# A change to a kernel

A Trainium2 kernel in Tile for eight cores. Each change is traced through the code before it is run; then its result is given, and at the end why.

## The inputs

From the reference program:

~~~python
kernel_name = 'mk_seq_postln_d1_jaxref_r4_3b8f8a'
~~~

The reference program's inputs, by name, type and shape, before any split over the cores:

~~~text
L0_attn_hidden_states: bfloat16 [8, 512, 512]
L0_attn_in_proj_w: bfloat16 [2048, 512]
L0_attn_conv_w: bfloat16 [1024, 4]
L0_attn_conv_b: bfloat16 [1024]
L0_attn_x_proj_w: bfloat16 [64, 1024]
L0_attn_dt_proj_w: bfloat16 [1024, 32]
L0_attn_dt_proj_b: bfloat16 [1024]
L0_attn_A_log: bfloat16 [1024, 16]
L0_attn_D: bfloat16 [1024]
L0_attn_out_proj_w: bfloat16 [512, 1024]
L0_ffn_gate_w: bfloat16 [8, 512]
L0_ffn_expert_w: bfloat16 [8, 512, 512]
L0_ffn_expert_b: bfloat16 [8, 512]
~~~

## The kernel

This version passes the check below.

~~~python
from concourse import mybir
import concourse.bass as bass
F32 = mybir.dt.float32
BF = mybir.dt.bfloat16
FH = mybir.dt.float16
AF = mybir.ActivationFunctionType
ALU = mybir.AluOpType
AX = ("core_a", "core_b", "hbm")
T = 128
NCH = 4
M = 8
NS = 16
NG = NCH * M * 4
NPE = 8
def input_shard_spec():
    return {
        "L0_attn_hidden_states": (AX, None, None),
        "L0_ffn_expert_w": (AX, None, None),
        "L0_attn_out_proj_w": (None, AX),
    }
def kernel(tc, ins, outs):
    nc = tc.nc
    PS = bass.MemoryType.PSUM
    g = {k.split("_", 2)[2] if k.startswith("L0_attn") or k.startswith("L0_ffn") else k: v for k, v in ins.items()}
    hid, w_in, conv_w, conv_b = g["hidden_states"], g["in_proj_w"], g["conv_w"], g["conv_b"]
    w_x, w_dt, b_dt, A_log, D_, w_o = g["x_proj_w"], g["dt_proj_w"], g["dt_proj_b"], g["A_log"], g["D"], g["out_proj_w"]
    gate_w, ew, eb = g["gate_w"], g["expert_w"], g["expert_b"]
    out = outs[0]
    groups = [list(range(8))]
    NPM = 4
    from contextlib import ExitStack
    with ExitStack() as st:
        pool = lambda name, bufs, **k: st.enter_context(tc.tile_pool(name=name, bufs=bufs, **k))
        cst = pool("cst", 1)
        stg = pool("stg", 2)
        wk = pool("wk", 2)
        wk1 = pool("wk1", 1)
        wk3 = pool("wk3", 3)
        dr = pool("dr", 2, space=bass.MemoryType.DRAM)
        pA = pool("pA", 1, space=PS)
        pB = pool("pB", 7 - 1 - NPM, space=PS)
        pY = pool("pY", 1, space=PS)
        pM = pool("pM", NPM, space=PS)
        st.enter_context(tc.manual_schedule(engines=None))
        x_sb = cst.tile([128, NCH, 512], BF, name="x_sb")
        ident = cst.tile([128, 128], BF, name="ident")
        identh = cst.tile([128, 128], FH, name="identh")
        ones = cst.tile([128, T], BF, name="ones")
        cw16 = cst.tile([128, M, 5], BF, name="cw16")
        cw = cst.tile([128, M, 5], F32, name="cw")
        smallw = wk3.tile([128, 2048], BF, name="h")
        xpn = smallw[:, 0:1024]
        dtn = smallw[:, 1024:2048].rearrange("p (m k) -> p m k", m=M)
        al = cst.tile([128, M, NS], BF, name="al")
        A32 = cst.tile([128, M, NS], F32, name="A32")
        D16 = cst.tile([128, M], BF, name="D16")
        gwn = wk3.tile([128, 512], BF, name="te")
        ebp = cst.tile([128, 512], BF, name="ebp")
        bias1 = cst.tile([128, 1], F32, name="bias1")
        g16 = cst.tile([128, 128], BF, name="g16")
        wT = cst.tile([128, 4, 2048], BF, name="wT")
        wall = cst.tile([128, 8, 5, 512], BF, name="wall")
        Dw = cst.tile([128, M, 5, 128], BF, name="Dw")
        DA = cst.tile([128, M, NPE, 128], BF, name="DA")
        DD = cst.tile([128, M, 128], BF, name="DD")
        xpT = cst.tile([128, M, 128], BF, name="xpT")
        dtT = cst.tile([128, 1024], BF, name="dtT")
        gwT = cst.tile([128, 4, 128], BF, name="gwT")
        xin = cst.tile([128, M, 3 + T], FH, name="xin")
        hl = cst.tile([128, M, NS], BF, name="hl")
        NDA = 8
        dAb = [cst.tile([128, 4, T], F32, name=f"dA{i}") for i in range(NDA)]
        wxs = stg.tile([128, 8, 512], BF, name="stg")
        wzs = stg.tile([128, 8, 512], BF, name="stg")
        nc.sync.dma_start(out=x_sb[:, 0, :], in_=hid[0, 0:128, :])
        def ld_wx(i):
            nc.sync.dma_start(out=wxs[:, 2 * i:2 * i + 2, :], in_=w_in[256 * i:256 * i + 256, :].rearrange("(m p) k -> p m k", p=128))
        ld_wx(0)
        nc.sync.dma_start(out=cw16[:, :, 0:4], in_=conv_w[:, :].rearrange("(m p) k -> p m k", p=128))
        nc.sync.dma_start(out=cw16[:, :, 4:5], in_=conv_b[:].rearrange("(m p o) -> p m o", p=128, o=1))
        ld_wx(1)
        ld_wx(2)
        nc.sync.dma_start(out=al[:], in_=A_log[:, :].rearrange("(m p) n -> p m n", p=128))
        ld_wx(3)
        nc.gpsimd.memset(ident[:], 1.0)
        nc.gpsimd.affine_select(out=ident[:], in_=ident[:], pattern=[[-1, 128]], compare_op=ALU.is_equal, fill=0.0, base=0, channel_multiplier=1)
        nc.gpsimd.memset(bias1[:], 1.0)
        nc.gpsimd.affine_select(out=bias1[:], in_=bias1[:], pattern=[[0, 1]], compare_op=ALU.is_equal, fill=0.0, base=-32, channel_multiplier=1)
        nc.vector.memset(smallw[:], 0.0)
        nc.vector.memset(ones[:], 1.0)
        nc.vector.memset(gwn[:], 0.0)
        nc.vector.memset(ebp[:], 0.0)
        nc.vector.memset(g16[:], 0.0)
        for i in range(NDA):
            nc.vector.memset(dAb[i][:, :, 0:1], 0.0)
        nc.sync.dma_start(out=xpn[0:32, :], in_=w_x[0:32, :])
        nc.sync.dma_start(out=xpn[64:80, :], in_=w_x[48:64, :])
        nc.sync.dma_start(out=xpn[96:112, :], in_=w_x[32:48, :])
        nc.sync.dma_start(out=dtn[:, :, 0:32], in_=w_dt[:, :].rearrange("(m p) k -> p m k", p=128))
        nc.sync.dma_start(out=dtn[:, :, 32:33], in_=b_dt[:].rearrange("(m p o) -> p m o", p=128, o=1))
        for i in range(2):
            nc.sync.dma_start(out=wzs[:, 4 * i:4 * i + 4, :], in_=w_in[1024 + 512 * i:1536 + 512 * i, :].rearrange("(m p) k -> p m k", p=128))
        nc.sync.dma_start(out=D16[:], in_=D_[:].rearrange("(m p) -> p m", p=128))
        nc.sync.dma_start(out=x_sb[:, 1:4, :], in_=hid[0, 128:512, :].rearrange("(c p) k -> p c k", p=128))
        nc.sync.dma_start(out=gwn[0:8, :], in_=gate_w[:, :])
        alt = [0]
        only = {"p": None}
        def pmt(dt=F32, shape=(4, 128)):
            if only["p"]:
                p, nm = only["p"]
                return p.tile([128, *shape], dt, name=nm)
            if wide[0]:
                alt[0] = (alt[0] + 1) % 7
                p, nm = [(pM, "pm"), (pB, "pb"), (pM, "pm"), (pA, "pa"), (pM, "pm"), (pB, "pb"), (pM, "pm")][alt[0]]
                return p.tile([128, *shape], dt, name=nm)
            return pM.tile([128, *shape], dt, name="pm")
        wide = [True]
        def acopy(d, s):
            nc.scalar.copy(d, s)
        def vcopy(d, s):
            nc.vector.tensor_copy(d, s)
        def transpose4(dst, srcs, ev, dt=BF):
            p = pmt(dt)
            for j, s in enumerate(srcs):
                nc.tensor.transpose(p[:, j, :], s, (ident if dt == BF else identh)[:])
            ev(dst, p[:])
        def load_exp_ln(sid=6):
            nc.scalar.add_instruction(mybir.InstLoadActFuncSet(name=nc.get_next_instruction_name(), act_func_set_id=sid, engine=mybir.EngineType.Activation))
        def prep_w(half, m, ev):
            src = wzs if half else wxs
            mm = half * 8 + m
            transpose4(wT[:, :, mm * 128:(mm + 1) * 128], [src[:, m, kt * 128:(kt + 1) * 128] for kt in range(4)], ev)
        def prep_Dw(hf):
            for m, k in [(m, k) for m in range(hf * 4, hf * 4 + 4) for k in range(4)] + [(m, 4) for m in range(hf * 4, hf * 4 + 4)]:
                if True:
                    nc.vector.tensor_scalar(out=Dw[:, m, k, :], in0=ident[:], scalar1=cw[:, m, k:k + 1], scalar2=None, op0=ALU.mult)
        def prep_Dw_p(sl):
            n = sl.stop - sl.start
            nc.gpsimd.tensor_tensor(out=Dw[:, sl], in0=ident[:].unsqueeze(1).unsqueeze(1).to_broadcast([128, n, 5, 128]),
                                    in1=cw16[:, sl].unsqueeze(3).to_broadcast([128, n, 5, 128]), op=ALU.mult)
        def prep_xpT(hf, ev):
            transpose4(xpT[:, hf * 4:hf * 4 + 4, :], [xpn[:, (hf * 4 + j) * 128:(hf * 4 + j + 1) * 128] for j in range(4)], ev)
        def prep_dtT(hf, ev):
            transpose4(dtT[:, hf * 512:(hf + 1) * 512].rearrange("p (j d) -> p j d", j=4), [dtn[:, hf * 4 + j, :] for j in range(4)], ev)
        def prep_DA_v(m):
            for i in range(NPE):
                n = i + 4 * (i // 4)
                nc.vector.tensor_scalar(out=DA[:, m, i, :], in0=ident[:], scalar1=A32[:, m, n:n + 1], scalar2=None, op0=ALU.mult)
        def prep_DA_p(m):
            for i in range(2):
                nc.gpsimd.tensor_tensor(out=DA[:, m, 4 * i:4 * i + 4, :], in0=ident[:].unsqueeze(1).to_broadcast([128, 4, 128]),
                                        in1=A32[:, m, 8 * i:8 * i + 4].unsqueeze(2).to_broadcast([128, 4, 128]), op=ALU.mult)
        def prep_DD():
            nc.gpsimd.tensor_tensor(out=DD[:], in0=ident[:].unsqueeze(1).to_broadcast([128, M, 128]),
                                    in1=D16[:].unsqueeze(2).to_broadcast([128, M, 128]), op=ALU.mult)
        own = {}
        def own_load():
            own["n"] = stg.tile([128, 8, 512], BF, name="stg")
            nc.sync.dma_start(out=own["n"][:, 0:4, :], in_=ew[0].rearrange("(a p) k -> p a k", p=128))
            nc.sync.dma_start(out=own["n"][:, 4, :].rearrange("p (a k) -> p a k", a=4), in_=w_o[:, :].rearrange("(a p) k -> p a k", p=128))
            nc.sync.dma_start(out=ebp[0:8, :], in_=eb[:, :])
            own["t"] = stg.tile([128, 8, 512], BF, name="stg")
        def own_T(i):
            n, t = own["n"], own["t"]
            if i < 4:
                srcs = [n[:, a, i * 128:(i + 1) * 128] for a in range(4)]
            else:
                srcs = [n[:, 4, a * 128:(a + 1) * 128] for a in range(4)]
            transpose4(t[:, i, :].rearrange("p (a o) -> p a o", a=4), srcs, vcopy)
        def own_send():
            with tc.collective(replica_groups=groups, shared_outs=[wall[:]], sems=1) as cc:
                (recv,) = cc.sems
                inc = cc.remote_dma_broadcast_einops(wall[:], own["t"][:, 0:5, :], remote_sem=recv, repeat="R p a f -> S p R a f")
                cc.wait_inc(recv, inc, acquire=[wall[:]])
        def prep_gate():
            transpose4(gwT[:], [gwn[:, kt * 128:(kt + 1) * 128] for kt in range(4)], vcopy)
        S = [dict() for _ in range(NCH)]
        def pro_xT(c, ev=acopy):
            s = S[c]
            s["xT"] = wk.tile([128, 4, T], BF, name="xT")
            transpose4(s["xT"][:], [x_sb[:, c, kt * 128:(kt + 1) * 128] for kt in range(4)], ev)
            s["xin"] = xin
            if c == 0:
                nc.gpsimd.memset(xin[:, :, 0:3], 0.0)
            else:
                nc.gpsimd.tensor_copy(xin[:, :, 0:3], xin[:, :, T:T + 3])
        def mm_w(c, p, j, m):
            for kt in range(4):
                nc.tensor.matmul(p[:, j, :], wT[:, kt, m * 128:(m + 1) * 128], S[c]["xT"][:, kt, :], start=(kt == 0), stop=(kt == 3))
        def pro_in(c, i, ev=acopy):
            s = S[c]
            hf, j = i // 4, i % 4
            if j == 0:
                s["pin"] = pmt()
            mm_w(c, s["pin"], j, i)
            if j == 3:
                ev(s["xin"][:, hf * 4:hf * 4 + 4, 3:3 + T], s["pin"][:])
        def pro_conv(c, m):
            s = S[c]
            hf, j = m // 4, m % 4
            if j == 0:
                s["pc", hf] = pmt()
            p = s["pc", hf]
            for k in range(4):
                nc.tensor.matmul(p[:, j, :], Dw[:, m, k, :], s["xin"][:, m, k:k + T], start=(k == 0), stop=False)
            nc.tensor.matmul(p[:, j, :], Dw[:, m, 4, :], ones[:], start=False, stop=True)
        def pro_z(c, i):
            s = S[c]
            hf, j = i // 4, i % 4
            if j == 0:
                s["pz", hf] = pmt()
            mm_w(c, s["pz", hf], j, 8 + i)
            if i == 0:
                s["sz"] = wk.tile([128, M, T], FH, name="sz")
            if j == 3:
                acopy(s["sz"][:, hf * 4:hf * 4 + 4, :], s["pz", hf][:])
        def silu_x(c, hf):
            s = S[c]
            if hf == 0:
                s["xc"] = wk.tile([128, M, T], FH, name="xc")
            nc.scalar.activation(s["xc"][:, hf * 4:hf * 4 + 4, :], s["pc", hf][:], AF.Silu)
        def silu_z(c):
            sz = S[c]["sz"]
            nc.scalar.activation(sz[:], sz[:], AF.Silu)
        def pro_silu(c):
            silu_x(c, 0)
            silu_x(c, 1)
            silu_z(c)
            if c == 1:
                silu_z(0)
                S[0]["zdone"] = G
            load_exp_ln()
        def pro_xp(c):
            s = S[c]
            xc = s["xc"]
            p = pmt(F32, (512,))
            s["pxp"] = p
            for m in range(M):
                nc.tensor.matmul(p[:, 0:T], xpT[:, m, :], xc[:, m, :], start=(m == 0), stop=(m == M - 1))
        def pro_xp2(c):
            s = S[c]
            xc, p = s["xc"], s["pxp"]
            for m in range(M):
                nc.tensor.matmul(p[:, T:T + NS], xc[:, m, :], xpT[:, m, 96:112], start=(m == 0), stop=(m == M - 1))
            s["dtC"] = wk.tile([128, T], BF, name="dtC")
            s["BT"] = wk.tile([128, NS], F32, name="BT")
            if c == 0:
                nc.vector.tensor_scalar(out=s["dtC"][:], in0=p[:, 0:T], scalar1=bias1[:], scalar2=None, op0=ALU.add)
                nc.vector.tensor_copy(s["BT"][:], p[:, T:T + NS])
            else:
                nc.scalar.activation(s["dtC"][:], p[:, 0:T], AF.Identity, bias=bias1[:])
                nc.scalar.copy(s["BT"][:], p[:, T:T + NS])
            cd = dr.tile([NS, T], BF, name="cd")
            nc.sync.dma_start(out=cd[:], in_=s["dtC"][64:80, :])
            s["Cb"] = wk.tile([128, NS, T], BF, name="Cb")
            nc.sync.dma_start(out=s["Cb"][:], in_=cd[:].partition_broadcast(128))
        def pro_Bd(c, q):
            s = S[c]
            if q == 0:
                s["Bd"] = wk.tile([128, NS, T], BF, name="Bd")
            s["nBd"] = q + 1
            if c == 0:
                for n in range(4 * q, 4 * q + 4):
                    nc.vector.tensor_scalar(out=s["Bd"][:, n, :], in0=ident[:], scalar1=s["BT"][:, n:n + 1], scalar2=None, op0=ALU.mult)
            else:
                nc.gpsimd.tensor_tensor(out=s["Bd"][:, 4 * q:4 * q + 4, :], in0=ident[:].unsqueeze(1).to_broadcast([128, 4, 128]),
                                        in1=s["BT"][:, 4 * q:4 * q + 4].unsqueeze(2).to_broadcast([128, 4, 128]), op=ALU.mult)
        def pro_dt(c, hf):
            s = S[c]
            if hf == 0:
                s["dl"] = wk.tile([128, M, T], BF, name="dl")
            p = pmt()
            for j in range(4):
                m = hf * 4 + j
                nc.tensor.matmul(p[:, j, :], dtT[:, m * 128:(m + 1) * 128], s["dtC"][:], start=True, stop=True)
            a = wk.tile([128, 4, T], F32, name="spa")
            nc.scalar.activation(a[:], p[:], AF.Abs)
            nc.scalar.activation(a[:], a[:], AF.Exp, scale=-1.0)
            nc.scalar.activation(a[:], a[:], AF.Ln, bias=1.0)
            s["spp", hf] = (p, a)
        def pro_sp(c, hf):
            s = S[c]
            p, a = s["spp", hf]
            sl = slice(hf * 4, hf * 4 + 4)
            nc.vector.scalar_tensor_tensor(out=s["dl"][:, sl, :], in0=p[:], scalar=0.0, in1=a[:], op0=ALU.max, op1=ALU.add)
            u = wk.tile([128, 4, T], BF, name="u")
            nc.vector.tensor_tensor(out=u[:], in0=s["dl"][:, sl, :], in1=s["xc"][:, sl, :], op=ALU.mult)
            s["u", hf] = u
            if hf == 1:
                s["uready"] = True
        def pro_u(c, hf):
            s = S[c]
            if hf == 0:
                s["uT"] = wk.tile([128, 1024], BF, name="uT")
            transpose4(s["uT"][:, hf * 512:(hf + 1) * 512].rearrange("p (j d) -> p j d", j=4), [s["u", hf][:, j, :] for j in range(4)], acopy)
        def pro_da0(c):
            s = S[c]
            e = wk1.tile([128, M, NS], F32, name="e0")
            nc.gpsimd.tensor_tensor(out=e[:], in0=A32[:], in1=s["dl"][:, :, 0:1].to_broadcast([128, M, NS]), op=ALU.mult)
            s["e0"] = e
        def pro_da0b(c):
            s = S[c]
            e = s["e0"]
            s["da0"] = wk1.tile([128, M, NS], F32, name="da0")
            nc.scalar.activation(s["da0"][:], e[:], AF.Exp)
        gt = {}
        def on_pe(G):
            return G % 4 == 0 or (G % 4 == 2 and G < 3 * 32)
        def g_pa(G):
            c, m, q = G // 32, (G // 4) % 8, G % 4
            s = S[c]
            pa = pA.tile([128, 4, T], F32, name="pa")
            for j in range(4):
                nc.tensor.matmul(pa[:, j, :], DA[:, m, 2 * q + j, :], s["dl"][:, m, :], start=True, stop=True)
            s["pa", m, q] = pa
        def g_exp(G):
            c, m, q = G // 32, (G // 4) % 8, G % 4
            dA = dAb[G % NDA]
            if on_pe(G):
                nc.scalar.activation(dA[:, :, 1:], S[c]["pa", m, q][:, :, 1:], AF.Exp)
            else:
                for j in range(4):
                    n = 4 * q + j
                    nc.scalar.activation(dA[:, j, 1:], S[c]["dl"][:, m, 1:], AF.Exp, scale=A32[:, m, n:n + 1])
        def g_pb(G):
            c, m, q = G // 32, (G // 4) % 8, G % 4
            s = S[c]
            pb = pB.tile([128, 4, T], F32, name="pb")
            nc.tensor.matmul(pb[:].rearrange("p a t -> p (a t)"), s["uT"][:, m * 128:(m + 1) * 128],
                             s["Bd"][:, 4 * q:4 * q + 4, :].rearrange("p a t -> p (a t)"), start=True, stop=(c == 0))
            if c > 0:
                nc.tensor.matmul(pb[:, :, 0], ident[:], gt[c, m][:, 4 * q:4 * q + 4], start=False, stop=True)
            s["pb", m, q] = pb
        def g_gt(c, m):
            if 0 < c < NCH:
                gt[c, m] = wk3.tile([128, NS], BF, name="gt")
                nc.gpsimd.tensor_tensor(out=gt[c, m][:], in0=S[c]["da0"][:, m, :], in1=hl[:, m, :], op=ALU.mult)
        def g_scan(G):
            c, m, q = G // 32, (G // 4) % 8, G % 4
            s = S[c]
            if q == 0:
                s["h", m] = wk3.tile([128, NS, T], BF, name="h")
            nc.vector.tensor_tensor_scan(s["h", m][:, 4 * q:4 * q + 4, :].rearrange("p a t -> p (a t)"),
                                         dAb[G % NDA][:].rearrange("p a t -> p (a t)"), s["pb", m, q][:].rearrange("p a t -> p (a t)"),
                                         0.0, ALU.mult, ALU.add)
        def g_prod(G):
            c, m, q = G // 32, (G // 4) % 8, G % 4
            s = S[c]
            h = s["h", m]
            if G >= NG - 2:
                if G == NG - 2:
                    s["pr", m, 3] = wk3.tile([128, 8, T], BF, name="pr")
                eng, sl = (nc.gpsimd, slice(0, 4)) if G == NG - 2 else (nc.vector, slice(4, 8))
                eng.tensor_tensor(out=s["pr", m, 3][:, sl, :], in0=h[:, 4 * q:4 * q + 4, :], in1=s["Cb"][:, 4 * q:4 * q + 4, :], op=ALU.mult)
                return
            pr = wk3.tile([128, 8, T], BF, name="pr")
            k = 4 * (q - 1)
            nc.gpsimd.tensor_tensor(out=pr[:], in0=h[:, k:k + 8, :], in1=s["Cb"][:, k:k + 8, :], op=ALU.mult)
            s["pr", m, q] = pr
            if q == 3 and c + 1 < NCH:
                nc.gpsimd.tensor_copy(hl[:, m, :], h[:, :, T - 1])
        def g_py(G, half):
            c, m, q = G // 32, (G // 4) % 8, G % 4
            s = S[c]
            py = py4[:, m % 4, :]
            if q == 1 and half == 0:
                nc.tensor.matmul(py, DD[:, m, :], s["xc"][:, m, :], start=True, stop=False)
            for j in range(4 * half, 4 * half + 4):
                nc.tensor.matmul(py, ident[:], s["pr", m, q][:, j, :], start=False, stop=(q == 3 and j == 7))
        def g_gate(c, m):
            s = S[c]
            if m == 0:
                s["yg"] = wk.tile([128, M, T], BF, name="yg")
            nc.vector.tensor_tensor(out=s["yg"][:, m, :], in0=py4[:, m % 4, :], in1=s["sz"][:, m, :], op=ALU.mult)
        def ln_stats(src, eps=1e-5):
            st6 = wk1.tile([128, 6], F32, name="st6")
            mv = wk1.tile([128, 2], F32, name="mv")
            rs = wk.tile([128, 2], F32, name="rs")
            ve = wk.tile([128, 2], F32, name="ve")
            nc.vector.bn_stats(st6[:], src)
            nc.vector.bn_aggr(mv[:], st6[:])
            nc.vector.tensor_scalar(out=ve[:, 0:1], in0=mv[:, 1:2], scalar1=eps, scalar2=None, op0=ALU.add)
            nc.vector.tensor_scalar(out=ve[:, 1:2], in0=mv[:, 0:1], scalar1=-1.0, scalar2=None, op0=ALU.mult)
            return rs, ve
        def ln_apply(dst, src, rsve):
            rs, ve = rsve
            nc.scalar.activation(rs[:, 0:1], ve[:, 0:1], AF.Ln)
            nc.scalar.activation(rs[:, 0:1], rs[:, 0:1], AF.Exp, scale=-0.5)
            nc.scalar.activation(rs[:, 1:2], ve[:, 1:2], AF.Copy, scale=rs[:, 0:1])
            nc.scalar.activation(dst, src, AF.Identity, bias=rs[:, 1:2], scale=rs[:, 0:1])
        def epi_out(c, i):
            s = S[c]
            if i == 0:
                s["po"] = pmt(F32, (512,)) if c < NCH - 1 else pA.tile([128, 512], F32, name="pa")
                nc.tensor.matmul(s["po"][:], ident[:], x_sb[:, c, :], start=True, stop=False)
            for m in ((0, 1), (2, 3, 4), (5, 6, 7), (5,), (6,), (7,))[i]:
                nc.tensor.matmul(s["po"][:], s["yg"][:, m, :], wall[:, m, 4, :], start=False, stop=(m == M - 1))
        def epi_ln1(c):
            s = S[c]
            s["rs1"] = ln_stats(s["po"][:])
        def epi_ln1b(c):
            s = S[c]
            s["x1"] = wk.tile([128, 512], FH, name="x1")
            ln_apply(s["x1"][:], s["po"][:], s["rs1"])
        def epi_x1T(c):
            s = S[c]
            s["x1T"] = wk.tile([128, 4, T], FH, name="x1T")
            transpose4(s["x1T"][:], [s["x1"][:, kt * 128:(kt + 1) * 128] for kt in range(4)], acopy, FH)
        def epi_gate1(c):
            s = S[c]
            p = pmt(F32, (512,))
            for kt in range(4):
                nc.tensor.matmul(p[:, 0:8], s["x1T"][:, kt, :], gwT[:, kt, 0:8], start=(kt == 0), stop=(kt == 3))
            s["plg"] = p
        def epi_gate1b(c):
            s = S[c]
            p = s["plg"]
            lg = wk1.tile([128, 8], F32, name="lg")
            nc.vector.tensor_copy(lg[:], p[:, 0:8])
            t8 = wk1.tile([128, 8], F32, name="t8")
            nc.vector.max(t8[:], lg[:])
            nm = wk1.tile([128, 1], F32, name="nm")
            nc.vector.tensor_scalar(out=nm[:], in0=t8[:, 0:1], scalar1=-1.0, scalar2=None, op0=ALU.mult)
            e8 = wk1.tile([128, 8], F32, name="e8")
            s["gate"] = (lg, t8, e8, nm)
        def epi_gate1c(c):
            lg, t8, e8, nm = S[c]["gate"]
            nc.scalar.activation(e8[:], lg[:], AF.Exp, bias=nm[:])
        def epi_gate2(c):
            s = S[c]
            lg, t8, e8, nm = s["gate"]
            ge = wk.tile([128, 8], F32, name="ge")
            sm = wk1.tile([128, 1], F32, name="sm")
            nc.vector.scalar_tensor_tensor(out=ge[:], in0=lg[:], scalar=t8[:, 1:2], in1=e8[:], op0=ALU.is_ge, op1=ALU.mult, accum_out=sm[:])
            nc.vector.reciprocal(sm[:], sm[:])
            nc.vector.tensor_scalar(out=ge[:], in0=ge[:], scalar1=sm[:], scalar2=None, op0=ALU.mult)
            s["ge"] = ge
            nc.vector.tensor_copy(g16[:, 0:8], ge[:])
        def epi_gate3(c):
            s = S[c]
            pt = pmt(BF)
            nc.tensor.transpose(pt[:, 0, :], g16[:], ident[:])
            s["gT"] = wk1.tile([128, 128], BF, name="gT")
            nc.scalar.copy(s["gT"][:], pt[:, 0, :])
        def epi_moe_mm(c, e, half=None):
            s = S[c]
            if half != 1:
                s["pe", e] = pmt(F32, (512,))
            for kt in (range(4) if half is None else range(2 * half, 2 * half + 2)):
                nc.tensor.matmul(s["pe", e][:], s["x1T"][:, kt, :], wall[:, e, kt, :], start=(kt == 0), stop=(kt == 3))
        def epi_moe_ev(c, e):
            s = S[c]
            if e in DVE_E[c]:
                if e == DVE_E[c][0]:
                    s["acc"] = wk1.tile([128, 512], FH, name="acc")
                nc.vector.scalar_tensor_tensor(out=s["acc"][:], in0=s["pe", e][:], scalar=s["ge"][:, e:e + 1],
                                               in1=(s["x1"] if e == DVE_E[c][0] else s["acc"])[:], op0=ALU.mult, op1=ALU.add)
            else:
                te = wk3.tile([128, 512], BF, name="te")
                nc.scalar.activation(te[:], s["pe", e][:], AF.Copy, scale=s["ge"][:, e:e + 1])
                s["te", e] = te
        def epi_moe_pf(c, alone=False):
            s = S[c]
            s["pf"] = pmt(F32, (512,))
            nc.tensor.matmul(s["pf"][:], s["gT"][:], ebp[:], start=True, stop=alone)
        def epi_moe_acc(c, e):
            s = S[c]
            if e == 7:
                nc.tensor.matmul(s["pf"][:], identh[:], s["acc"][:], start=False, stop=True)
            elif e not in DVE_E[c]:
                nc.tensor.matmul(s["pf"][:], ident[:], s["te", e][:], start=False, stop=False)
        def epi_fin(c):
            s = S[c]
            s["rs2"] = ln_stats(s["pf"][:])
        def epi_finb(c):
            s = S[c]
            rs = s["rs2"]
            s["res"] = wk1.tile([128, 512], BF, name="res")
            ln_apply(s["res"][:], s["pf"][:], rs)
        def epi_send(c):
            s = S[c]
            ev = stg.tile([128, 8, 512], BF, name="stg")
            with tc.collective(replica_groups=groups, shared_outs=[ev[:]], sems=1) as cc:
                (recv,) = cc.sems
                inc = cc.remote_dma_broadcast_einops(ev[:], s["res"][:], remote_sem=recv, repeat="R p f -> S p R f")
                cc.wait_inc(recv, inc, acquire=[ev[:]])
            s["ev"] = ev
        def epi_store(c):
            nc.sync.dma_start(out=out[:, c * 128:(c + 1) * 128, :].rearrange("r p f -> p r f"), in_=S[c]["ev"][:])
        def U(cost, gap, f, *a, act=0.0, ps=0, need=0, tag=None, after=()):
            def run():
                f(*a)
            run.nm = getattr(f, '__name__', '') + str(a)
            run.head = run.early = False
            ch = a[0] if a else 0
            run.act, run.ps, run.need, run.tag, run.after = act, ps, max(need, ps), tag and (ch, tag), [((ch, t), lag) for t, lag in after]
            return (cost, gap, run)
        def four(i, act=0.43):
            return dict(ps={0: 1, 3: -1}.get(i % 4, 0), act=act if i % 4 == 3 else 0.0)
        def pro_phase1(c):
            L = [U(264, 0, pro_xT, c, act=0.43, need=1)]
            L += [U(264, 2 if i == 0 else 0, pro_in, c, i, **four(i)) for i in range(8)]
            L += [U(330, 0, pro_conv, c, i, ps=int(i % 4 == 0)) for i in range(4)]
            L += [U(264, 0, pro_z, c, i, **four(i)) for i in range(8)]
            L += [U(330, 0, pro_conv, c, i, ps=int(i % 4 == 0)) for i in range(4, 8)]
            return L
        def pro_phase2(c):
            A = [U(528, 1, pro_xp, c, ps=1), U(528, 0, pro_xp2, c, act=0.3, ps=-1), U(264, 2, pro_dt, c, 0, act=1.4, ps=1), U(264, 0, pro_dt, c, 1, act=1.4, ps=1),
                 U(0, 3, pro_sp, c, 0, ps=-1), U(0, 0, pro_sp, c, 1, ps=-1), U(0, 0, pro_da0, c), U(0, 3, pro_da0b, c, act=0.2)]
            B = [U(264, 1, pro_u, c, 0, act=0.43, need=1), U(264, 0, pro_u, c, 1, act=0.43, need=1)]
            return A, B
        def weave(A, B):
            out_ = []
            na, nb = len(A), len(B)
            ib = 0
            for ia, a in enumerate(A):
                out_.append(a)
                while ib * na < (ia + 1) * nb and ib < nb:
                    out_.append(B[ib])
                    ib += 1
            return out_ + B[ib:]
        def epi_units(c):
            def ev(e):
                return U(0, 0, epi_moe_ev, c, e, act=0.0 if e in DVE_E[c] else 0.52, ps=-1, tag=f"ev{e}", after=((f"mm{e}", 1), ("g2", 1)))
            def mm(e):
                return [U(530, 0, epi_moe_mm, c, e, 0, ps=1, after=(("xt", 0),)), U(530, 0, epi_moe_mm, c, e, 1, tag=f"mm{e}")]
            L = [U(800, 0, epi_out, c, 0, ps=1), U(800, 0, epi_out, c, 1), U(800, 0, epi_out, c, 2, tag="o"),
                 U(0, 0, epi_ln1, c, tag="ls", after=(("o", 1),)), U(0, 0, epi_ln1b, c, act=0.95, ps=-1, tag="ln", after=(("ls", 1),)),
                 U(264, 0, epi_x1T, c, act=0.43, need=1, tag="xt", after=(("ln", 0),)),
                 U(100, 0, epi_gate1, c, ps=1, tag="g1", after=(("xt", 0),)), U(0, 0, epi_gate1b, c, ps=-1, tag="g1b", after=(("g1", 1),)),
                 U(0, 0, epi_gate1c, c, act=0.2, tag="g1c", after=(("g1b", 1),)), U(0, 0, epi_gate2, c, tag="g2", after=(("g1c", 0.5),)),
                 *mm(0), *mm(1),
                 U(60, 0, epi_gate3, c, act=0.15, need=1, tag="g3", after=(("g2", 1),)), U(264, 0, epi_moe_pf, c, ps=1, after=(("g3", 0.2),))]
            for e in range(8):
                L.append(ev(e))
                if e + 2 < 8:
                    L += mm(e + 2)
                if e > 0 and (e - 1) not in DVE_E[c]:
                    L.append(U(264, 0, epi_moe_acc, c, e - 1, after=((f"ev{e-1}", 0),)))
            L += [U(264, 0, epi_moe_acc, c, 7, tag="acc", after=(("ev7", 1),)), U(0, 0, epi_fin, c, tag="fs", after=(("acc", 1),)), U(0, 0, epi_finb, c, act=0.95, ps=-1, tag="fin", after=(("fs", 1),)),
                  U(0, 0, epi_send, c, tag="send", after=(("fin", 1),)), U(0, 0, epi_store, c, after=(("send", 4),))]
            for i in range(10):
                L[i][2].head = i < 7
                L[i][2].early = True
            return L
        def pro_list(c):
            L = []
            P1 = pro_phase1(c + 1) if c + 1 < NCH else []
            if c == 0:
                pw = [U(264, 0, prep_w, 1, m, vcopy, need=1) for m in range(8)]
                L += [U(264, 0, pro_dt, 0, 1, act=1.4, ps=1), ] + pw[0:3] + [U(0, 1, pro_sp, 0, 1, ps=-1), U(264, 1, pro_u, 0, 1, act=0.43, need=1)]
                L += pw[3:] + [U(0, 0, own_load)]
                L += [U(264, 1 if i == 0 else 0, pro_z, 0, i, **four(i)) for i in range(8)]
            if c + 1 == NCH:
                return L
            A, B = pro_phase2(c + 1)
            if c > 0:
                P1 = P1[:13] + [U(0, "s8", lambda: None)] + P1[13:]
            L += P1 + [U(0, "hole5" if c == 0 else "hole4", pro_silu, c + 1, ps=-2)]
            if c == 0:
                L += [U(264, 0, own_T, i, need=1) for i in range(5)] + [U(264, 0, prep_gate, need=1), U(0, 0, own_send)]
            L += A + B
            return L
        DVE_E = {0: (1, 4, 7), 1: (1, 7), 2: (1, 7), 3: (1, 3, 4, 5, 6)}
        ASC = 0.78
        DBG = True
        load_exp_ln()
        warm = pY.tile([128, 4, T], F32, name="py4")
        def warm_up(n):
            for i in range(n):
                nc.tensor.matmul(warm[:, i % 4, :], ident[:], ident[:], start=True, stop=True)
        def Dw_v(m, ks):
            for k in ks:
                nc.vector.tensor_scalar(out=Dw[:, m, k, :], in0=ident[:], scalar1=cw[:, m, k:k + 1], scalar2=None, op0=ALU.mult)
        warm_up(14)
        pro_xT(0, vcopy)
        warm_up(4)
        nc.vector.tensor_copy(cw[:, 0:4, :], cw16[:, 0:4, :])
        prep_w(0, 0, acopy)
        prep_w(0, 1, vcopy)
        Dw_v(0, range(5))
        for sl in (slice(3, 4), slice(4, 6), slice(6, 8)):
            prep_Dw_p(sl)
        pro_in(0, 0)
        pro_in(0, 1)
        prep_w(0, 2, acopy)
        prep_w(0, 3, vcopy)
        Dw_v(1, range(3))
        prep_w(0, 4, acopy)
        prep_w(0, 5, vcopy)
        Dw_v(1, range(3, 5))
        Dw_v(2, range(2))
        pro_in(0, 2)
        pro_in(0, 3)
        nc.scalar.activation(A32[:], al[:], AF.Exp)
        load_exp_ln(18)
        prep_w(0, 6, vcopy)
        prep_w(0, 7, vcopy)
        Dw_v(2, range(2, 5))
        pro_in(0, 4)
        pro_in(0, 5)
        for m in range(2):
            pro_conv(0, m)
        pro_in(0, 6)
        pro_in(0, 7, vcopy)
        nc.vector.tensor_scalar(out=A32[:], in0=A32[:], scalar1=-1.0, scalar2=None, op0=ALU.mult)
        for m in range(2, 4):
            prep_DA_p(m)
        prep_DD()
        for m in range(2, 4):
            pro_conv(0, m)
        silu_x(0, 0)
        prep_xpT(0, vcopy)
        prep_xpT(1, vcopy)
        for i in range(4, 8):
            pro_conv(0, i)
        silu_x(0, 1)
        load_exp_ln()
        prep_dtT(0, vcopy)
        prep_dtT(1, vcopy)
        pro_xp(0)
        pro_xp2(0)
        pro_dt(0, 0)
        pro_Bd(0, 0)
        prep_DA_v(0)
        pro_sp(0, 0)
        g_pa(0)
        pro_u(0, 0)
        pro_Bd(0, 1)
        prep_DA_v(1)
        for m in range(4, 8):
            prep_DA_p(m)
        nc.gpsimd.tensor_copy(identh[:], ident[:])
        wide[0] = False
        py4 = pY.tile([128, 4, T], F32, name="py4")
        LE = NDA - 2
        CMAX = 1000.0
        BUD = [1000.0, 750.0, 750.0, 800.0]
        npa = 0
        exp_done = {-1: 0.0, -2: 0.0}
        act_free = 0.0
        for n in range(2):
            g_exp(n)
            exp_done[n] = 0.0
            npa += 1
        g_pb(0)
        PYL = 4
        GDL = 2
        pq, eqs, gates = [], [], []
        psum = [0]
        rel = []
        res = {}
        stt = {"p": [9, 0.0], "e": [9, 0.0]}
        done = {"p": 0.0, "e": 0.0}
        def ready(q, key, k, force):
            cost, gap, f = q[0]
            if psum[0] + f.need + sum(t > G for t in rel) > NPM:
                return False
            if gap == "s8":
                return k >= 6
            if isinstance(gap, str):
                return force or npa - G >= 5
            if force:
                return True
            if any(G < res.get(t, 1e9) + lag for t, lag in f.after):
                return False
            if stt[key][0] < min(gap, 3) or (gap and G < stt[key][1] - 0.3):
                return False
            return f.act < 0.9 or npa - G >= 4
        def emit(q, key, k):
            nonlocal act_free
            cost, gap, f = q.pop(0)
            f()
            hole = int(gap[4:]) if isinstance(gap, str) and gap[0] == "h" else 0
            if DBG:
                print('DBG', key, G // 32, k, npa - G, round(act_free - G, 2), f.nm, psum[0], round(credit, 0))
            act_free = max(act_free, G) + ASC * (hole + f.act)
            psum[0] += f.ps
            rel[:] = [t for t in rel if t > G]
            if f.act or hole:
                for _ in range(max(-f.ps, 1 if f.need > f.ps == 0 else 0)):
                    rel.append(act_free)
            done[key] += cost
            if f.nm.startswith("pro_xp2"):
                bdq.extend((min(act_free + 0.5 + 2 * i, G - k + 22 + 2 * i), G // 32 + 1, i) for i in range(4))
            if f.tag:
                res[f.tag] = act_free if f.act else G
            stt[key][0] = 0
            if hole or f.act:
                stt[key][1] = act_free
            elif gap:
                stt[key][1] = 0.0
            return cost
        credit = 0.0
        last_pe = 0
        bdq = [(0, 0, 2), (0, 0, 3)]
        sq = []
        for G in range(NG):
            k = G % 32
            c = G // 32
            if k == 0 and G < NG:
                assert not pq, len(pq)
                pq = pro_list(c)
                stt["p"] = [9, 0.0]
                done["p"] = 0.0
            if k == 6 and 0 < c < NCH:
                eqs.append(epi_units(c - 1))
            P = G - PYL - 2 - GDL
            if P >= 0 and P % 4 == 3:
                gates.append((P // 32, (P // 4) % 8))
            while gates and (gates[0][0] > 0 or G >= S[0].get("zdone", 99) + 3):
                g_gate(*gates.pop(0))
            if bdq and G % 2 == 0 and G >= bdq[0][0]:
                _, bc, bi = bdq.pop(0)
                pro_Bd(bc, bi)
            if G + 1 < NG:
                while bdq and (G + 1) // 32 == bdq[0][1] and bdq[0][2] <= (G + 1) % 4:
                    _, bc, bi = bdq.pop(0)
                    pro_Bd(bc, bi)
                g_pb(G + 1)
            emitted = 0
            while npa < NG and npa <= G + LE and emitted < 2 and (npa < 32 or "uready" in S[npa // 32]):
                if on_pe(npa):
                    if exp_done.get(last_pe, 0.0) > G - 0.3 and npa > G + 2:
                        break
                    g_pa(npa)
                    last_pe = npa
                g_exp(npa)
                act_free = max(act_free, G) + ASC * (0.45 if on_pe(npa) else 1.1)
                exp_done[npa] = act_free
                npa += 1
                emitted += 1
            if G < NG:
                g_scan(G)
                if G % 4 == 3 and G + 5 < NG and G >= 27:
                    g_gt((G + 5) // 32, ((G + 5) // 4) % 8)
                if G % 2 == 1 or G == NG - 2:
                    g_prod(G)
            for half in range(2):
                P = G - PYL - half
                if P >= 0 and P % 2 == 1 and P < NG:
                    g_py(P, half)
            for key in stt:
                stt[key][0] += 1
            if G in (NG - 6, NG - 3):
                epi_out(c, int(G == NG - 3))
            credit = min(credit + BUD[c] + (100.0 if k < 16 and 0 < c < 3 else 0.0), CMAX)
            force = k >= 26
            for q in eqs:
                while q and q[0][2].nm.startswith(("epi_send", "epi_store")):
                    sq.append(q.pop(0))
            eqs = [q for q in eqs if q]
            if sq and ready(sq, "e", k, False):
                emit(sq, "e", k)
            while pq or eqs:
                order = [q for q in eqs if q and q[0][2].head] + [pq] + [q for q in eqs if q and not q[0][2].head]
                pick = None
                for q in order:
                    key = "p" if q is pq else "e"
                    if not q:
                        continue
                    if key == "e":
                        if q is not eqs[0] and (not q[0][2].early or (q[0][2].need and psum[0] + q[0][2].need + sum(t > G for t in rel) >= NPM)):
                            continue
                        if q[0][2].need and not ready(q, key, k, False):
                            for i in range(1, min(4, len(q))):
                                if q[i][2].nm.startswith("epi_moe_ev") and ready(q[i:], key, k, False):
                                    q.insert(0, q.pop(i))
                                    break
                    fo = force and key == "p"
                    if ready(q, key, k, fo) and (fo or q[0][0] == 0 or credit >= q[0][0] / 2):
                        pick = q
                        break
                if pick is None:
                    break
                credit -= emit(pick, "p" if pick is pq else "e", k)
                if pick is not pq and not pick:
                    eqs = [q for q in eqs if q]
            if k == 31:
                print("DBG", c, [len(q) for q in eqs], credit)
        c = NCH - 1
        s = S[c]
        rest = sq + [u for q in eqs for u in q]
        while any(u[2].nm.startswith(("epi_moe_pf", "epi_gate", "epi_x1T", "epi_ln1")) for u in rest):
            rest.pop(0)[2]()
        def run(kind, n=99, e=None):
            i = 0
            while i < len(rest) and n > 0:
                if rest[i][2].nm.startswith(kind):
                    rest.pop(i)[2]()
                    n -= 1
                else:
                    i += 1
        def run_acc():
            left = {u[2].nm[-2] for u in rest if u[2].nm.startswith("epi_moe_ev")}
            while rest and any(u[2].nm.startswith("epi_moe_acc") for u in rest) and next(u[2].nm[-2] for u in rest if u[2].nm.startswith("epi_moe_acc")) not in left:
                run("epi_moe_acc", 1)
        g_py(NG - 5, 1)
        g_py(NG - 3, 0)
        g_py(NG - 3, 1)
        epi_out(c, 3)
        g_py(NG - 1, 0)
        g_py(NG - 1, 1)
        g_gate(c, 6)
        epi_out(c, 4)
        g_gate(c, 7)
        while any(u[2].nm.startswith("epi_moe_mm") for u in rest):
            run("epi_moe_ev", 1)
            run("epi_moe_mm", 2)
            run_acc()
        run("epi_moe_ev", 2)
        epi_out(c, 5)
        run_acc()
        run("epi_moe_ev")
        run_acc()
        epi_ln1(c)
        epi_ln1b(c)
        pw = pB.tile([128, 512], F32, name="pb")
        for i in range(4):
            nc.tensor.matmul(pw[:], ident[:], x_sb[:, c, :], start=True, stop=True)
        run("epi_fin", 1)
        only["p"] = pA, "pa"
        epi_x1T(c)
        epi_gate1(c)
        only["p"] = pB, "pb"
        epi_moe_mm(c, 0)
        epi_gate1b(c)
        epi_gate1c(c)
        epi_moe_mm(c, 1)
        epi_gate2(c)
        only["p"] = pM, "pm"
        epi_moe_mm(c, 2)
        x7 = wk3.tile([128, 512], BF, name="te")
        nc.vector.tensor_scalar(out=x7[:], in0=s["x1"][:], scalar1=s["ge"][:, 7:8], scalar2=None, op0=ALU.mult)
        epi_moe_ev(c, 0)
        epi_moe_ev(c, 1)
        run("epi_finb")
        run("epi_send")
        epi_moe_mm(c, 3)
        only["p"] = pA, "pa"
        epi_gate3(c)
        only["p"] = pM, "pm"
        epi_moe_pf(c)
        epi_moe_ev(c, 2)
        epi_moe_mm(c, 4)
        x7T = wk3.tile([128, 8, T], BF, name="pr")
        only["p"] = pA, "pa"
        transpose4(x7T[:, 0:4, :], [x7[:, kt * 128:(kt + 1) * 128] for kt in range(4)], acopy)
        only["p"] = pB, "pb"
        epi_moe_acc(c, 0)
        epi_moe_ev(c, 3)
        epi_moe_mm(c, 5)
        epi_moe_ev(c, 4)
        epi_moe_acc(c, 2)
        epi_moe_mm(c, 6)
        epi_moe_ev(c, 5)
        epi_moe_ev(c, 6)
        for kt in range(4):
            nc.tensor.matmul(s["pf"][:], x7T[:, kt, :], wall[:, 7, kt, :], start=False, stop=False)
        nc.tensor.matmul(s["pf"][:], identh[:], s["acc"][:], start=False, stop=True)
        only["p"] = None
        run("epi_store")
        epi_fin(c)
        epi_finb(c)
        epi_send(c)
        epi_store(c)
        assert not rest, [u[2].nm for u in rest]
~~~

## The check

Each version is built for the chip and then run in the instruction-level simulator with its race detector on. The run must end, and the outputs must be finite and agree with the reference within bounds. A version can fail by a data race, a semaphore race, a deadlock, NaN or inf, wrong values, a read of memory that it has not written, or a refusal by the build. The simulator fills memory that was never written with NaN and refuses most reads of bytes that still belong to an earlier tile. Tile gives a tile its slot at its first write; tiles of one tag take their slots in the order in which the code first writes them, while other ready work may be reordered; a deadlock over slots is found when the kernel is built.

## Change 1, to the kernel above

~~~diff
--- before.py
+++ after.py
@@ -492,7 +492,7 @@
                 f(*a)
             run.nm = getattr(f, '__name__', '') + str(a)
             run.head = run.early = False
-            ch = a[0] if a else 0
+            run.ch = ch = a[0] if a else 0
             run.act, run.ps, run.need, run.tag, run.after = act, ps, max(need, ps), tag and (ch, tag), [((ch, t), lag) for t, lag in after]
             return (cost, gap, run)
         def four(i, act=0.43):
@@ -645,7 +645,7 @@
             npa += 1
         g_pb(0)
         PYL = 4
-        GDL = 2
+        GDL = 3
         pq, eqs, gates = [], [], []
         psum = [0]
         rel = []
@@ -657,7 +657,11 @@
             if psum[0] + f.need + sum(t > G for t in rel) > NPM:
                 return False
             if gap == "s8":
-                return k >= 6
+                return k >= GDL + 4
+            if f.nm.startswith("epi_out") and f.nm.endswith("2)") and G < 32 * (f.ch + 1) + 5 + GDL:
+                return False
+            if f.nm.startswith("pro_z") and f.nm.endswith("3)") and G < 32 * (f.ch - 1) + 5 + GDL:
+                return False
             if isinstance(gap, str):
                 return force or npa - G >= 5
             if force:
~~~

### Trace

1. The diff, hunk by hunk.
 - `run.ch = ch = ...` stores each unit's first argument on its closure. It touches no memory.
 - `GDL = 2` becomes `GDL = 3`, which moves the loop's `g_gate` calls. These read the `py4` bank and `sz` and write `yg`.
 - `"s8"` now waits for `k >= GDL + 4`, that is 7 instead of 6.
 - Two new holds in `ready` delay `epi_out(c, 2)` (reads `yg`) and `pro_z(c, 3)` (first write of tag `sz`).

2. `run.ch`: is it defined on every unit that `ready` sees? Every queue entry comes from `U`, which sets it. The bare lambda has no arguments and gets 0. Its name begins with neither `epi_out` nor `pro_z`, so `f.ch` is not used for it. Closed by `run.ch = ch = a[0] if a else 0`.

3. Gate timing. `P = G - PYL - 2 - GDL` was G-8 and is now G-9. A gate is appended when `P % 4 == 3`, so the gate of global group index 4M'+3 (M' = 8c + m) comes at G = 4M'+12.
 - First: M'=0 at G=12 (held further by `zdone` for c=0).
 - Middle: (0,7) has P=31 and comes at G=40, which is k=8 of chunk 1.
 - The product that ends M' is issued by `g_py(P, 1)` with P = G-5, so at G = 4M'+8. The gate therefore still follows the complete sum.

4. Does the later gate collide with reuse of a `py4` column? Columns are `m % 4`. Group M'+4 starts with `start=True` at q=1, half 0: P = 4M'+17, G = 4M'+21. The gate at 4M'+12 is issued earlier, so Tile orders the overwrite behind the read. The Skill's page on PSUM says that a `first_mm` clears written-bits of the whole bank, not data. The last matmul of M' is at 4M'+8 and the start of M'+1 at 4M'+9, so no open sum loses its bits. Those times do not involve `GDL`. Closed for c>0; for c=0 the `zdone` rule is unaltered.

5. The `epi_out(c, 2)` hold: it reads `yg` for m = 5, 6, 7. Gate (c,7) has P = 32c+31 and comes at G = 32(c+1)+8. The hold is `G < 32 * (f.ch + 1) + 5 + GDL`, the same 32(c+1)+8, and gates are issued earlier in the body than the queues. It matches for chunks 0 to 2.

6. The `pro_z(c, 3)` hold: `sz` has two `wk` slots, and i=3 performs the first write through `acopy`. Chunk c takes the slot of c-2, whose last gate comes at 32(c-2)+40 = 32(c-1)+8, exactly the hold. For c=0 and c=1 the limits are -24 and 8, with no old slot to wait for. Can it leave `pq` full at `assert not pq`? The limit falls at k=8 of the chunk that issues it, well before `force` at k=26. A full schedule count cannot be formed by hand, but the delay is small.

7. The last trips. `for G in range(NG)` has NG = 4*8*4 = 128, so the last G is 127.
 - Before: P = 119 at G=127, 119 % 4 = 3, and gate (3, (119//4) % 8) = (3,5) was issued.
 - After: P = 118 at G=127, 118 % 4 = 2, so nothing is appended. The last appended is P = 115 at G=124, gate (3,4).
 Does the tail supply m=5? It calls only `g_gate(c, 6)` and `g_gate(c, 7)`, and nothing drains `gates` or adds to it after the loop. Gate (3,5) is never emitted.

8. Who then reads it? `epi_out(c, 3)` in the tail selects `(5,)` and runs `nc.tensor.matmul(s["po"][:], s["yg"][:, m, :], ...)` with m=5. The only writer of `yg[:, 5, :]` is `g_gate(c, 5)`. Chunk 3's `yg` is created at its m=0 gate in `wk`, bufs 2, so its slot is the one chunk 1 used. Those 128 bf16 columns were written by chunk 1's tile and not by this one. The simulator refuses most reads of bytes that still belong to an earlier tile.

9. Remaining places: the loop's `epi_out` for chunk 3 runs at G=122 with m 0, 1 and at G=125 with m 2, 3, 4. Gates come at 108, 112, 116, 120 and 124, so those reads are covered. `g_gate(c, 6)` and `g_gate(c, 7)` precede `epi_out(c, 4)` and `epi_out(c, 5)`. No cycle of waits arises from a missing write.

10. Weighing: the holds and the PSUM reuse agree with the new delay. The tail was not shifted with it. The missing gate (3,5) is certain on every schedule, and the matmul of `epi_out(3, 3)` meets it. The forecast is a read of a region still holding chunk 1's `yg`, before any wrong output can be compared.

Verdict before the run: it reads memory that it has not written, or goes out of bounds (chance of passing: 3 in 100).

### Result

The version read memory that it had not written, or went out of bounds.

~~~text
concourse.bass_interp.WorkerFailure: Worker process crashed during simulation: 1 (exit code 1), 2 (exit code 1), 3 (exit code 1), 4 (exit code 1), 5 (exit code 1), 6 (exit code 1), 7 (exit code 1), 8 (exit code 1)
Worker 1 raised RuntimeError: Attempt to read data for sbuf tensor yg_3145 (id: 255) accessed memory that's potentially conflicting with
- yg_1625 (line 373, id: 116)
(The other workers' errors are in this exception's `raised`, and on stderr.)
~~~

## Trying a fix

Steps 7 and 8 found this fault: `yg_3145` is chunk 3's `yg`, whose m=5 columns lack a gate, and `yg_1625` is chunk 1's tile in the same slot. Line 373 belongs to `yg_1625`'s entry. The tail must issue gate (3,5) before `epi_out(c, 3)`.

~~~diff
--- before.py
+++ after.py
@@ -800,4 +800,5 @@
             while rest and any(u[2].nm.startswith("epi_moe_acc") for u in rest) and next(u[2].nm[-2] for u in rest if u[2].nm.startswith("epi_moe_acc")) not in left:
                 run("epi_moe_acc", 1)
+        g_gate(c, 5)
         g_py(NG - 5, 1)
         g_py(NG - 3, 0)
~~~

The sum of (3,5) ends with `g_py(119, 1)` at G=124, so a gate after the loop reads a complete column before `epi_out(c, 3)` reads `yg`. Gates 6 and 7 keep their places. The extra `py4` read waits only on earlier work, so no cycle appears. The first run passed the build and both asserts on the queues, and this line adds no queue unit. A fault hidden behind the crash remains the small risk. Chance of passing: 95 in 100.

The patched version passed the check.

The run confirms the missing gate (3,5) and that no second fault follows in the check; the patched version was not run on a chip. The patch cures the fault and gives up no part of the change. It leaves the tail fixed by hand: with `GDL` back at 2 the gate would be issued twice, and at 5 the gate (3,4) would follow the `epi_out` of `NG - 3` that reads it.

## Why change 1 failed

The deciding rule comes from the stated check: most reads of bytes that still belong to an earlier tile are refused, and the matmul's read of `yg` here was. Before the change `GDL = 2` protected the tail, since the last trip itself appended (3,5) and only m=6 and m=7 were left over. By the code a chip would be harmed too: the matmul would add stale gated values into chunk 3's output.

The trace in hindsight. The forecast was right. Step 7 decided it by running the last trip, and step 8 carried the missing write to its reader. Step 6 rested partly on a guess, "the delay is small"; the run reached simulation, so `assert not pq` held. Step 4 left chunk 0 on the `zdone` rule without computing it; the patched version keeps `GDL = 3` and passes, so that doubt did not become a failure in the check. The trace named no second fault, and the run of the patched version showed none.

To carry over. When a software-pipeline delay constant grows, recompute which items the loop's last trip still emits and compare them with the hand-written tail, item by item.
